# Rescheduling the hand-synchronised pipeline: a later step for the sum, scale and product stages, with downstream stages and tail moved to match

A Trainium2 kernel in raw Bass, reviewed for correctness before it was run.

## The reference

~~~python
import numpy as np
import jax
import jax.numpy as jnp
def _softmax(x, axis=-1):
    return jax.nn.softmax(x, axis=axis)
def _gelu(x):
    return jax.nn.gelu(x, approximate=True)
def _silu(x):
    return jax.nn.silu(x)
def _sigmoid(x):
    return jax.nn.sigmoid(x)
def _layernorm(x, axis=-1, eps=1e-05):
    m = jnp.mean(x, axis=axis, keepdims=True)
    v = jnp.var(x, axis=axis, keepdims=True)
    return (x - m) / jnp.sqrt(v + eps)
def _scatter_add(tgt, idx, src, axis=0):
    return tgt.at[idx].add(src)
def _segment_sum(src, seg, n):
    return jax.ops.segment_sum(src, seg, n)
kernel_name = 'mk_dlrm_tower_d1_rec_r8_f7c4b3'
def setup_inputs(seed: int=0):
    np.random.seed(seed)
    _w = jnp.asarray
    def _rec_inputs():
        import jax
        import jax.numpy as jnp
        _tk = jax.random.key(seed)
        ids = jnp.stack([jax.random.randint(jax.random.fold_in(_tk, 200 + f), (2048,), 0, v, jnp.int32) for f, v in enumerate([12500, 1250, 125000, 12500, 1000, 12500, 1000, 12500, 125000, 1000, 1000, 1000, 1000, 125000, 12500, 1250, 1000, 1250, 1250, 12500, 12500, 1000, 12500, 1000, 1250, 1250])], axis=1)
        tbl_0 = 0.05 * jax.random.normal(jax.random.fold_in(_tk, 500 + 0), (12500, 64), jnp.float32)
        tbl_1 = 0.05 * jax.random.normal(jax.random.fold_in(_tk, 500 + 1), (1250, 64), jnp.float32)
        tbl_2 = 0.05 * jax.random.normal(jax.random.fold_in(_tk, 500 + 2), (125000, 64), jnp.float32)
        tbl_3 = 0.05 * jax.random.normal(jax.random.fold_in(_tk, 500 + 3), (12500, 64), jnp.float32)
        tbl_4 = 0.05 * jax.random.normal(jax.random.fold_in(_tk, 500 + 4), (1000, 64), jnp.float32)
        tbl_5 = 0.05 * jax.random.normal(jax.random.fold_in(_tk, 500 + 5), (12500, 64), jnp.float32)
        tbl_6 = 0.05 * jax.random.normal(jax.random.fold_in(_tk, 500 + 6), (1000, 64), jnp.float32)
        tbl_7 = 0.05 * jax.random.normal(jax.random.fold_in(_tk, 500 + 7), (12500, 64), jnp.float32)
        tbl_8 = 0.05 * jax.random.normal(jax.random.fold_in(_tk, 500 + 8), (125000, 64), jnp.float32)
        tbl_9 = 0.05 * jax.random.normal(jax.random.fold_in(_tk, 500 + 9), (1000, 64), jnp.float32)
        tbl_10 = 0.05 * jax.random.normal(jax.random.fold_in(_tk, 500 + 10), (1000, 64), jnp.float32)
        tbl_11 = 0.05 * jax.random.normal(jax.random.fold_in(_tk, 500 + 11), (1000, 64), jnp.float32)
        tbl_12 = 0.05 * jax.random.normal(jax.random.fold_in(_tk, 500 + 12), (1000, 64), jnp.float32)
        tbl_13 = 0.05 * jax.random.normal(jax.random.fold_in(_tk, 500 + 13), (125000, 64), jnp.float32)
        tbl_14 = 0.05 * jax.random.normal(jax.random.fold_in(_tk, 500 + 14), (12500, 64), jnp.float32)
        tbl_15 = 0.05 * jax.random.normal(jax.random.fold_in(_tk, 500 + 15), (1250, 64), jnp.float32)
        tbl_16 = 0.05 * jax.random.normal(jax.random.fold_in(_tk, 500 + 16), (1000, 64), jnp.float32)
        tbl_17 = 0.05 * jax.random.normal(jax.random.fold_in(_tk, 500 + 17), (1250, 64), jnp.float32)
        tbl_18 = 0.05 * jax.random.normal(jax.random.fold_in(_tk, 500 + 18), (1250, 64), jnp.float32)
        tbl_19 = 0.05 * jax.random.normal(jax.random.fold_in(_tk, 500 + 19), (12500, 64), jnp.float32)
        tbl_20 = 0.05 * jax.random.normal(jax.random.fold_in(_tk, 500 + 20), (12500, 64), jnp.float32)
        tbl_21 = 0.05 * jax.random.normal(jax.random.fold_in(_tk, 500 + 21), (1000, 64), jnp.float32)
        tbl_22 = 0.05 * jax.random.normal(jax.random.fold_in(_tk, 500 + 22), (12500, 64), jnp.float32)
        tbl_23 = 0.05 * jax.random.normal(jax.random.fold_in(_tk, 500 + 23), (1000, 64), jnp.float32)
        tbl_24 = 0.05 * jax.random.normal(jax.random.fold_in(_tk, 500 + 24), (1250, 64), jnp.float32)
        tbl_25 = 0.05 * jax.random.normal(jax.random.fold_in(_tk, 500 + 25), (1250, 64), jnp.float32)
        _rk = jax.random.fold_in(_tk, 7)
        r_dense_t = 7.22013e-05 + 1.00017 * jax.random.normal(jax.random.fold_in(_rk, 101), (2048, 256), jnp.float32)
        W_top1 = 0.0360844 * jax.random.normal(jax.random.fold_in(_tk, 801), (768, 512), jnp.float32)
        W_top2 = 0.0441942 * jax.random.normal(jax.random.fold_in(_tk, 802), (512, 256), jnp.float32)
        W_top3 = 0.0625 * jax.random.normal(jax.random.fold_in(_tk, 803), (256, 1), jnp.float32)
        b_top1 = jnp.zeros((512,), jnp.float32)
        b_top2 = jnp.zeros((256,), jnp.float32)
        return (r_dense_t, ids, tbl_0, tbl_1, tbl_2, tbl_3, tbl_4, tbl_5, tbl_6, tbl_7, tbl_8, tbl_9, tbl_10, tbl_11, tbl_12, tbl_13, tbl_14, tbl_15, tbl_16, tbl_17, tbl_18, tbl_19, tbl_20, tbl_21, tbl_22, tbl_23, tbl_24, tbl_25, W_top1, b_top1, W_top2, b_top2, W_top3)
    r_dense_t, ids, tbl_0, tbl_1, tbl_2, tbl_3, tbl_4, tbl_5, tbl_6, tbl_7, tbl_8, tbl_9, tbl_10, tbl_11, tbl_12, tbl_13, tbl_14, tbl_15, tbl_16, tbl_17, tbl_18, tbl_19, tbl_20, tbl_21, tbl_22, tbl_23, tbl_24, tbl_25, W_top1, b_top1, W_top2, b_top2, W_top3 = _rec_inputs()
    def _L0_rec_setup():
        import jax, jax.numpy as jnp
        import numpy as np
        EPS = 1e-05
        NI = 33
        TRIL_I, TRIL_J = np.tril_indices(NI, k=-1)
        def layer_norm(x, g, b):
            m = jnp.mean(x, axis=-1, keepdims=True)
            v = jnp.mean(jnp.square(x - m), axis=-1, keepdims=True)
            return (x - m) * jax.lax.rsqrt(v + EPS) * g + b
        key = jax.random.key(seed)
        ks = jax.random.split(key, 8)
        B, D_DENSE, N_SP, D_SP = (4096, 256, 26, 64)
        E, PROJ, MAXD, NFLAT = (128, 32, 512, 528)
        dense_t = jax.random.normal(ks[0], (B, D_DENSE), dtype=jnp.float32)
        sparse_t = jax.random.normal(ks[1], (B, N_SP, D_SP), dtype=jnp.float32)
        Wd = jax.random.normal(ks[2], (E, D_DENSE), dtype=jnp.float32) / np.sqrt(D_DENSE)
        Ws = jax.random.normal(ks[3], (E, D_SP), dtype=jnp.float32) / np.sqrt(D_SP)
        Wsi = jax.random.normal(ks[4], (PROJ, N_SP), dtype=jnp.float32) / np.sqrt(N_SP)
        Wl = jax.random.normal(ks[5], (MAXD, NFLAT), dtype=jnp.float32) / np.sqrt(NFLAT)
        gd = jnp.ones((E,), jnp.float32)
        bd = jnp.zeros((E,), jnp.float32)
        gs = jnp.ones((E,), jnp.float32)
        bs = jnp.zeros((E,), jnp.float32)
        gsi = jnp.ones((PROJ,), jnp.float32)
        bsi = jnp.zeros((PROJ,), jnp.float32)
        gl = jnp.ones((MAXD,), jnp.float32)
        bl = jnp.zeros((MAXD,), jnp.float32)
        return {'dense_t': dense_t, 'sparse_t': sparse_t, 'Wd': Wd, 'gd': gd, 'bd': bd, 'Ws': Ws, 'gs': gs, 'bs': bs, 'Wsi': Wsi, 'gsi': gsi, 'bsi': bsi, 'Wl': Wl, 'gl': gl, 'bl': bl, 'dims_in_use': 384}
    _L0_rec_all = _L0_rec_setup()
    _L0_rec_in = {k: v for k, v in _L0_rec_all.items() if k in ('Wd', 'gd', 'bd', 'Ws', 'gs', 'bs', 'Wsi', 'gsi', 'bsi', 'Wl', 'gl', 'bl')}
    del _L0_rec_all
    return {'r_dense_t': r_dense_t, 'ids': ids, 'tbl_0': tbl_0, 'tbl_1': tbl_1, 'tbl_2': tbl_2, 'tbl_3': tbl_3, 'tbl_4': tbl_4, 'tbl_5': tbl_5, 'tbl_6': tbl_6, 'tbl_7': tbl_7, 'tbl_8': tbl_8, 'tbl_9': tbl_9, 'tbl_10': tbl_10, 'tbl_11': tbl_11, 'tbl_12': tbl_12, 'tbl_13': tbl_13, 'tbl_14': tbl_14, 'tbl_15': tbl_15, 'tbl_16': tbl_16, 'tbl_17': tbl_17, 'tbl_18': tbl_18, 'tbl_19': tbl_19, 'tbl_20': tbl_20, 'tbl_21': tbl_21, 'tbl_22': tbl_22, 'tbl_23': tbl_23, 'tbl_24': tbl_24, 'tbl_25': tbl_25, 'W_top1': W_top1, 'b_top1': b_top1, 'W_top2': W_top2, 'b_top2': b_top2, 'W_top3': W_top3, 'L0_rec_Wd': _L0_rec_in['Wd'], 'L0_rec_gd': _L0_rec_in['gd'], 'L0_rec_bd': _L0_rec_in['bd'], 'L0_rec_Ws': _L0_rec_in['Ws'], 'L0_rec_gs': _L0_rec_in['gs'], 'L0_rec_bs': _L0_rec_in['bs'], 'L0_rec_Wsi': _L0_rec_in['Wsi'], 'L0_rec_gsi': _L0_rec_in['gsi'], 'L0_rec_bsi': _L0_rec_in['bsi'], 'L0_rec_Wl': _L0_rec_in['Wl'], 'L0_rec_gl': _L0_rec_in['gl'], 'L0_rec_bl': _L0_rec_in['bl']}
def reference(r_dense_t, ids, tbl_0, tbl_1, tbl_2, tbl_3, tbl_4, tbl_5, tbl_6, tbl_7, tbl_8, tbl_9, tbl_10, tbl_11, tbl_12, tbl_13, tbl_14, tbl_15, tbl_16, tbl_17, tbl_18, tbl_19, tbl_20, tbl_21, tbl_22, tbl_23, tbl_24, tbl_25, W_top1, b_top1, W_top2, b_top2, W_top3, L0_rec_Wd, L0_rec_gd, L0_rec_bd, L0_rec_Ws, L0_rec_gs, L0_rec_bs, L0_rec_Wsi, L0_rec_gsi, L0_rec_bsi, L0_rec_Wl, L0_rec_gl, L0_rec_bl):
    import jax
    import jax.numpy as jnp
    def _L0_rec_ref(dense_t, sparse_t, Wd, gd, bd, Ws, gs, bs, Wsi, gsi, bsi, Wl, gl, bl, dims_in_use):
        import jax, jax.numpy as jnp
        import numpy as np
        EPS = 1e-05
        NI = 33
        TRIL_I, TRIL_J = np.tril_indices(NI, k=-1)
        def layer_norm(x, g, b):
            m = jnp.mean(x, axis=-1, keepdims=True)
            v = jnp.mean(jnp.square(x - m), axis=-1, keepdims=True)
            return (x - m) * jax.lax.rsqrt(v + EPS) * g + b
        x = layer_norm(dense_t @ Wd.T, gd, bd)
        y = layer_norm(jnp.einsum('bnd,ed->bne', sparse_t, Ws), gs, bs)
        y = jnp.einsum('bne,pn->bep', y, Wsi)
        y = layer_norm(y, gsi, bsi)
        y = jnp.swapaxes(y, 1, 2)
        T = jnp.concatenate([x[:, None, :], y], axis=1)
        Z = jnp.einsum('bnd,bmd->bnm', T, T)
        Zflat = Z[:, TRIL_I, TRIL_J]
        out = layer_norm(Zflat @ Wl.T, gl, bl)
        maxd = out.shape[-1]
        mask = (jnp.arange(maxd) < dims_in_use).astype(out.dtype)
        return out * mask
    e = jnp.stack([tbl_0[ids[:, 0]], tbl_1[ids[:, 1]], tbl_2[ids[:, 2]], tbl_3[ids[:, 3]], tbl_4[ids[:, 4]], tbl_5[ids[:, 5]], tbl_6[ids[:, 6]], tbl_7[ids[:, 7]], tbl_8[ids[:, 8]], tbl_9[ids[:, 9]], tbl_10[ids[:, 10]], tbl_11[ids[:, 11]], tbl_12[ids[:, 12]], tbl_13[ids[:, 13]], tbl_14[ids[:, 14]], tbl_15[ids[:, 15]], tbl_16[ids[:, 16]], tbl_17[ids[:, 17]], tbl_18[ids[:, 18]], tbl_19[ids[:, 19]], tbl_20[ids[:, 20]], tbl_21[ids[:, 21]], tbl_22[ids[:, 22]], tbl_23[ids[:, 23]], tbl_24[ids[:, 24]], tbl_25[ids[:, 25]]], axis=1)
    z = _L0_rec_ref(r_dense_t, e, L0_rec_Wd, L0_rec_gd, L0_rec_bd, L0_rec_Ws, L0_rec_gs, L0_rec_bs, L0_rec_Wsi, L0_rec_gsi, L0_rec_bsi, L0_rec_Wl, L0_rec_gl, L0_rec_bl, 384)
    z = z.reshape(z.shape[0], -1)
    h = jnp.concatenate([z, r_dense_t], axis=1)
    h = jnp.maximum(h @ W_top1 + b_top1, 0.0)
    h = jnp.maximum(h @ W_top2 + b_top2, 0.0)
    y = h @ W_top3
    return y
_drawn_inputs = setup_inputs
def setup_inputs(seed=0):
    import zlib
    import numpy as np
    out = dict(_drawn_inputs(seed))
    spreads = {'b_top1': (0.0, 0.1),
     'b_top2': (0.0, 0.1),
     'L0_rec_gd': (1.0, 0.6),
     'L0_rec_bd': (0.0, 0.8),
     'L0_rec_gs': (1.0, 0.6),
     'L0_rec_bs': (0.0, 0.1),
     'L0_rec_gsi': (1.0, 0.2),
     'L0_rec_bsi': (0.0, 0.1),
     'L0_rec_gl': (1.0, 0.2),
     'L0_rec_bl': (0.0, 0.1)}
    factors = {}
    for name, (base, spread) in spreads.items():
        noise = np.random.default_rng([zlib.crc32(name.encode()), seed]).standard_normal(out[name].shape)
        drawn = base * np.exp(spread * noise) if base else spread * noise
        out[name] = jnp.asarray(drawn.astype(out[name].dtype))
    for name, factor in factors.items():
        out[name] = (out[name] * factor).astype(out[name].dtype)
    return out
~~~

## The kernel before

This version passed the check below.

Parts that the change does not touch are left out, as marked.

~~~python
from contextlib import ExitStack
import numpy as np
import concourse.bass as bass
from concourse import mybir
F32 = mybir.dt.float32
I32 = mybir.dt.int32
ALU = mybir.AluOpType
ACT = mybir.ActivationFunctionType
AX = mybir.AxisListType
P = 128
B = 2048
NS = 26
D = 64
E = 128
PR = 32
MAXD = 512
KEEP = 384
DD = 256
H1, H2 = 512, 256
EPS = 1e-5
UNIT = 128
NU = B // UNIT
BLK = 64
TILES = BLK * NS // P
COLS = 2 * D
SUP = 256
NSUP = B // SUP
GRP = 16
ZC = PR + 2
C0 = 2
CZ = C0 + ZC
SLOTS = 6
SPAN = ((0, 11, 2, 2), (11, 23, 4, 2), (23, 32, 6, 0))
BASE = (0, 22, 70)
QS = 8
KT1 = (KEEP + DD) // P
EB = 3
DB = 4
GROUPS = ((0, 4), (4, 7), (7, 10), (10, 13))
PIECES = ((0, 2), (2, 4), (4, 6))
HALVES = ((0, 2), (2, 4)), ((4, 6), (6, 7)), ((7, 9), (9, 10)), ((10, 12), (12, 13))
WIDE = 2
TILE = PR * WIDE
ROUNDS = ((0, 4), (4, 8))
NR = len(ROUNDS)
def first_sample(t):
    return P * t // NS
def mix_pieces(h):
    out = []
    for t in range(GRP * NS * h // P, (GRP * NS * (h + 1) - 1) // P + 1):
        lo = max(GRP * h, first_sample(t))
        hi = min(GRP * (h + 1) - 1, (P * t + P - 1) // NS)
        out.append((t, lo, hi - lo + 1))
    return out
TURN_AT, GRAM_AT, SCALE_AT, MIX_AT, PROJ_AT, CHAIN_AT, PROD_AT, ZOUT_AT = 1, 1, 1, 2, 2, 2, 3, 3
XCOL_AT, SUMCOL_AT, MOVE_AT, FLAT_AT, TURNZ_AT, GAINZ_AT = 2, 3, 6, 8, 11, 12
TOP1_AT, TOP2_AT, TOP3_AT = (17, 18, 19), 23, 24
LAST = NSUP - 1
TAIL = 8 * LAST + 7
LAST1_AT, LAST2_AT, LAST3_AT = (TAIL + 6, TAIL + 7), (TAIL + 7, TAIL + 8), (TAIL + 8, TAIL + 9)
RELU1_AT, RELU2_AT = (TAIL + 7, TAIL + 8), (TAIL + 8, TAIL + 9)
STEPS = TAIL + 11
def chunk(s, lag):
    c = s - lag
    return (c // 4, c % 4) if 0 <= c < 4 * NU else None
def unit(s, lag):
    c = s - lag
    return c // 4 if c >= 0 and c % 4 == 0 and c // 4 < NU else None
def sup(s, lag):
    c = s - lag
    return c // 8 if c >= 0 and c % 8 == 0 and c // 8 < NSUP else None
def x_of(s, part):
    if s == part:
        return 0
    i = sup(s, part - 4)
    return i if i else None
def top1_of(s, part):
    if s == TAIL + (3, 3, 4)[part]:
        return LAST - 1
    j = sup(s, TOP1_AT[part])
    return j if j is not None and j < LAST - 1 else None
def top2_of(s):
    if s == TAIL + 5:
        return LAST - 1
    j = sup(s, TOP2_AT)
    return j if j is not None and j < LAST - 1 else None
def top3_of(s):
    if s == TAIL + 6:
        return LAST - 1
    j = sup(s, TOP3_AT)
    return j if j is not None and j < LAST - 1 else None
def col_of(s, lag):
    if s == lag:
        return 0
    u = unit(s, lag - 1)
    return u if u else None
def flat_of(s):
    if s > TAIL:
        return {TAIL + 1: (NU - 2, (0,)), TAIL + 2: (NU - 2, (1, 2)), TAIL + 5: (NU - 1, (0, 1, 2))}.get(s)
    for piece in range(3):
        u = unit(s, FLAT_AT + piece)
        if u is not None:
            return u, (piece,)
    return None
def turn_z_of(s):
    if s > TAIL:
        return {TAIL + 3: NU - 2, TAIL + 6: NU - 1}.get(s)
    return unit(s, TURNZ_AT)
def gains_z_of(s):
    if s > TAIL + 1:
        return {TAIL + 5: NU - 2, TAIL + 7: NU - 1}.get(s)
    return unit(s, GAINZ_AT)
def half_of(s, steps):
    return steps.index(s) if s in steps else None
def dlrm(nc, x_in, out):
    with ExitStack() as ctx:
        def sb(name, shape, dt=F32):
            return ctx.enter_context(nc.sbuf_tensor(name, shape, dt))
        def ps(name):
            return ctx.enter_context(nc.psum_tensor(name, [P, 512], F32))
        def sem(name):
            return ctx.enter_context(nc.semaphore(name))
        ids = sb("ids", [P, NU * 2 * TILES], I32)
        row0 = sb("row0", [P, 2 * TILES], I32)
        eye = sb("eye", [P, P])
        ones = sb("ones", [P, P])
        epsc = sb("epsc", [P, 1])
        wt2 = sb("wt2", [P, E])
        gsb = sb("gsb", [P, E])
        wc2 = sb("wc2", [P, P])
        gram_w = sb("gram_w", [P, P])
        proj = sb("proj", [P, E])
        mixrows = sb("mixrows", [P, TILES, PR])
        mixmask = sb("mixmask", [P, TILES, 6])
        mix_w = sb("mix_w", [P, TILES, 6, PR])
        cvec = sb("cvec", [P, PR])
        biasc = sb("biasc", [P, PR])
        small = sb("small", [P, 24])
        vecs = sb("vecs", [P, 21])
        gscol, gdcol, bdcol, gpcol, bpcol = (vecs[:, c:c + 1] for c in range(5))
        bscol, growcol = vecs[:, 5:6], vecs[:, 20:21]
        glc, blc = vecs[:, 6:9], vecs[:, 9:12]
        b1c, b2c, w3c = vecs[:, 12:16], vecs[:, 16:18], vecs[:, 18:20]
        gq = sb("gq", [P, SLOTS])
        bq = sb("bq", [P, QS])
        wdt = sb("wdt", [P, 2, E])
        wz = sb("wz", [P, SLOTS, MAXD])
        w1 = sb("w1", [P, KT1, H1])
        w2 = sb("w2", [P, 4, H2])
        sel = sb("sel", [P, 4, P])
        emb = sb("emb", [P, EB, TILES, COLS])
        embt = sb("embt", [P, 2, 512])
# ... lines 153 to 169 left out
        zn = sb("zn", [P, KEEP])
        part = sb("part", [P, MAXD])
        hst = sb("hst", [P, 6])
        hmv = sb("hmv", [P, 2])
# ... lines 174 to 195 left out
        turned, embt_ok, grammed, prod_ok = sem("turned"), sem("embt_ok"), sem("grammed"), sem("prod_ok")
        var_ok, vclip_ok, std_ok, rstd_ok, scaled = (
            sem("var_ok"), sem("vclip_ok"), sem("std_ok"), sem("rstd_ok"), sem("scaled"))
        mixed, u_ok, projected = sem("mixed"), sem("u_ok"), sem("projected")
        y_ok, sq_ok, ssum_ok, sstd_ok, srs_ok, t_ok = (
            sem("y_ok"), sem("sq_ok"), sem("ssum_ok"), sem("sstd_ok"), sem("srs_ok"), sem("t_ok"))
        xcol_ok, z_done, zc_ok, sumcol_ok = sem("xcol_ok"), sem("z_done"), sem("zc_ok"), sem("sumcol_ok")
        zs_in, zr_ok = [sem("zs_in0"), sem("zs_in1")], sem("zr_ok")
        flat_done, hst_ok, hmv_ok, hstd_ok, hrs_ok, zn_ok = (
            sem("flat_done"), sem("hst_ok"), sem("hmv_ok"), sem("hstd_ok"), sem("hrs_ok"), sem("zn_ok"))
        znt_done, zt_ok = sem("znt_done"), sem("zt_ok")
        top1_done, h1_ok = sem("top1_done"), sem("h1_ok")
        last_done = sem("last_done")
        top2_done, h2_ok, top3_done, y_out = sem("top2_done"), sem("h2_ok"), sem("top3_done"), sem("y_out")
        x_done, xst_ok, xmv_ok, xstd_ok, xrs_ok, xn_ok, xt_done, xs_ok, sx_done, sx_ok = (
            sem("x_done"), sem("xst_ok"), sem("xmv_ok"), sem("xstd_ok"), sem("xrs_ok"), sem("xn_ok"),
            sem("xt_done"), sem("xs_ok"), sem("sx_done"), sem("sx_ok"))
        stored = sem("stored")
        N_SMALL = 9
        N_LATE = 6
        def after(eng, s, value):
            if value > 0:
                eng.wait_ge(s, value)
        def rows_from(b, j, part):
            v0, v1, rows, col = SPAN[part]
            low = TILE * (j // WIDE) + j % WIDE + WIDE * v0
            return zbig[low:low + WIDE * (v1 - v0 - 1) + 1:WIDE, b, j % WIDE, col:col + SLOTS * rows, :]
        def rows_to(j, part):
            v0, v1, rows, col = SPAN[part]
            return zs[BASE[part]:BASE[part] + (v1 - v0) * rows, j]
        block = ctx.enter_context(nc.Block())
        @block.gpsimd
        def _(pool):
            pool.wait_ge(ids_ok, 1)
            for u in range(NU):
                e = u % EB
                for c in range(4):
                    after(pool, mixed, 4 * (u - EB) + min(c + 2, 4))
                    after(pool, turned, 4 * u + c - 1)
                    for part, (t0, t1) in enumerate(HALVES[c]):
                        if part == 1:
                            after(pool, z_done, NR * (4 * u + c - 4) + 1)
                        for t in range(t0, t1):
                            for a in range(2):
                                col = 2 * TILES * u + 2 * t + a
                                pool.indirect_dma_start(
                                    emb[:, e, t, D * a:D * a + D], None, x_in["tables"],
                                    bass.IndirectOffsetOnAxis(ap=ids[:, col:col + 1], axis=0),
                                ).then_inc(emb_in[e][c], 16)
        @block.sync
        def _(sp):
            def load_dense(i):
                after(sp, top1_done, 2 * (i - DB) + 2)
                sp.dma_start(dense[:, i % DB, :, :], x_in["dense"][:, :, SUP * i:SUP * i + SUP]
                             ).then_inc(dense_in[i % DB], 16)
            sp.dma_start(ids[:, :], x_in["ids"]).then_inc(ld_ids, 16)
            sp.dma_start(row0[:, :], x_in["row0"]).then_inc(ld_ids, 16)
            sp.dma_start(wt2[0:D, :], x_in["wst"]).then_inc(ld_small, 16)
            sp.dma_start(wt2[D:P, :], x_in["wst"]).then_inc(ld_small, 16)
            sp.dma_start(eye[:, :], x_in["eye"]).then_inc(ld_small, 16)
            sp.dma_start(gsb[:, :], x_in["gs"].partition_broadcast(P)).then_inc(ld_small, 16)
            sp.dma_start(vecs[:, :], x_in["vecs"]).then_inc(ld_small, 16)
            sp.dma_start(wdt[:, :, :], x_in["wdt"]).then_inc(ld_small, 16)
            sp.dma_start(mixrows[:, :, :], x_in["mixrows"]).then_inc(ld_small, 16)
            sp.dma_start(mixmask[:, :, :], x_in["mixmask"]).then_inc(ld_small, 16)
            sp.dma_start(wsib, x_in["wsi"].partition_broadcast(P)).then_inc(ld_small, 16)
            load_dense(0)
            sp.dma_start(wfull[:, :, :], x_in["wfull"]).then_inc(ld_late, 16)
            sp.dma_start(bq[:, :], x_in["bq"]).then_inc(ld_late, 16)
            sp.dma_start(wz[:, :, :], x_in["wrows"]).then_inc(ld_late, 16)
            sp.dma_start(gq[:, :], x_in["gq"]).then_inc(ld_late, 16)
            sp.dma_start(wx, x_in["wx"]).then_inc(ld_late, 16)
            sp.dma_start(sel[:, :, :], x_in["sel"]).then_inc(ld_late, 16)
            for i in range(1, DB):
                load_dense(i)
            sp.dma_start(w1[:, :, :], x_in["w1"]).then_inc(ld_mlp, 16)
            sp.dma_start(w2[:, :, :], x_in["w2"]).then_inc(ld_mlp, 16)
            def move_products(u):
                sp.wait_ge(zc_ok, 4 * NR * (u + 1))
                sp.wait_ge(sumcol_ok, u + 1)
                after(sp, zr_ok, u)
                for j in range(4 if u < NU - 1 else 2):
                    for part in range(3):
                        sp.dma_start(rows_to(j, part), rows_from(u % 2, j, part)).then_inc(zs_in[u % 2], 16)
            for s in range(STEPS):
                u = unit(s, MOVE_AT)
                if u is not None:
                    move_products(u)
                i = sup(s, TOP2_AT)
                if i is not None and i + DB < NSUP:
                    load_dense(i + DB)
            sp.wait_ge(stored, 16 * NSUP)
        @block.tensor
        def _(pe):
            pe.wait_ge(pre_v, 3)
            pe.transpose(bank_t[:, 0:P], wt2[:, :], eye[:, :]).then_inc(pre_p, 1)
            pe.wait_ge(pre_a, 1)
            pe.matmul(bank_u[:, 0:D], wc2[:, :], wc2[:, 0:D], start=True, stop=True).then_inc(pre_p, 1)
            pe.wait_ge(pre_a, 3)
            def turn(u, k):
                e, (t0, t1) = u % EB, GROUPS[k]
                pe.wait_ge(emb_in[e][k], 16 * 2 * (t1 - t0) * (u // EB + 1))
                after(pe, embt_ok, 4 * u + k)
                after(pe, zc_ok, NR * (4 * u + k - 2))
                for t in range(t0, t1):
                    mm = pe.transpose(bank_t[:, P * (t - t0):P * (t - t0) + P], emb[:, e, t, :], eye[:, :])
                mm.then_inc(turned, 1)
            def gram(u, k):
                t0, t1 = GROUPS[k]
                pe.wait_ge(embt_ok, 4 * u + k + 1)
                after(pe, scaled, 4 * u + k)
                for t in range(t0, t1):
                    o = P * (t - t0)
                    mm = pe.matmul(bank_g[:, o:o + P], embt[:, k % 2, o:o + P], gram_w[:, :],
                                   start=True, stop=True)
                mm.then_inc(grammed, 1)
            def mix(u, h):
                e = u % EB
                pieces = mix_pieces(h)
                if u == 0 and h == 0:
                    pe.wait_ge(pre_v, 9)
                pe.wait_ge(scaled, 4 * u + h + 1)
                after(pe, u_ok, 4 * u + h)
                for c, (t, lo, cnt) in enumerate(pieces):
                    o = PR * (lo - GRP * h)
                    w0 = PR * (lo - first_sample(t))
                    mm = pe.matmul(
                        bank_u[:, o:o + PR * cnt], emb[:, e, t, :],
                        mix_w[:, t, :, :].rearrange("p s v -> p (s v)")[:, w0:w0 + PR * cnt],
                        start=(c == 0), stop=(c == len(pieces) - 1), skip_group_check=True)
                mm.then_inc(mixed, 1)
            def project(u, h):
                pe.wait_ge(u_ok, 4 * u + h + 1)
                after(pe, y_ok, 2 * (4 * u + h))
                for a in range(2):
                    q = slice(D * a, D * a + D)
                    mm = pe.matmul(bank_y[a][:, :], proj[q, :], us[q, h % 2, :], start=True, stop=True)
                mm.then_inc(projected, 1)
            def products(u, h, i):
                if i == 0:
                    pe.wait_ge(t_ok, 4 * u + h + 1)
                    pe.wait_ge(xcol_ok, u + 1)
                after(pe, zc_ok, NR * (4 * u + h))
                o_bank = (bank_z, bank_t)[i]
                g0, g1 = ROUNDS[i]
                for g in range(g0, g1):
                    for q in range(4 // WIDE):
                        o = ZC * WIDE * (g - g0)
                        some = tt[:, u % 2, 4 // WIDE * (8 * h + g) + q, :, :].rearrange("p c w -> p (c w)")
                        mm = pe.matmul(o_bank[TILE * q:TILE * q + TILE, o:o + ZC * WIDE],
                                       some[:, C0 * WIDE:ZC * WIDE], some, start=True, stop=True)
                mm.then_inc(z_done, 1)
            def flat(u, piece):
                s0, s1 = PIECES[piece]
# ... lines 350 to 380 left out
            def open_last():
                pe.wait_ge(y_ok, 8 * NU)
                pe.wait_ge(zc_ok, 4 * NR * NU)
                for c in range(4):
                    for t in (3, 4):
                        pe.matmul(last_banks[c][:, 0:UNIT], w1[:, t, P * c:P * c + P],
                                  dense[:, LAST % DB, t - 3, UNIT:2 * UNIT], start=(t == 3), stop=False)
            def last1(a):
                cols = slice(UNIT * a, UNIT * a + UNIT)
                pe.wait_ge(zt_ok, NU - 1 + a)
                if a == 0:
                    pe.wait_ge(scaled, 4 * NU)
                for c in range(4):
                    if a == 0:
# ... lines 395 to 404 left out
            def last2(a):
# ... lines 406 to 410 left out
                else:
                    pe.wait_ge(zt_ok, NU)
                for c in range(2):
                    for t in range(4):
# ... lines 415 to 417 left out
            def last3(a):
                cols = slice(UNIT * a, UNIT * a + UNIT)
                pe.wait_ge(h2_ok, LAST + 1 + a)
                pe.wait_ge(t_ok, 4 * NU)
                pe.wait_ge(zc_ok, 4 * NR * NU)
                for c in range(2):
                    mm = pe.matmul(bank_z[0:1, cols], w3c[:, c:c + 1], h2[:, c, cols],
# ... lines 425 to 459 left out
            def late(s):
                if s == 4:
                    pe.wait_ge(late_v, 2)
                    pe.matmul(bank_h[:, :], sel[:, 0, :], part[:, :], start=True, stop=True).then_inc(late_p, 1)
                if s == 5:
                    pe.wait_ge(late_v, 4)
                    pe.matmul(bank_h[:, :], sel[:, 1, :], part[:, :], start=True, stop=True).then_inc(late_p, 1)
                if s == 6:
                    pe.wait_ge(late_v, 5)
                    pe.matmul(bank_h[:, :], sel[:, 2, :], part[:, :], start=True, stop=True).then_inc(late_p, 1)
                if s == 7:
                    pe.wait_ge(late_v, 6)
                    pe.matmul(bank_h[:, :], sel[:, 3, :], wx, start=True, stop=True).then_inc(late_p, 1)
            for s in range(STEPS):
                c = chunk(s, TURN_AT)
                if c:
                    turn(*c)
                c = chunk(s, MIX_AT)
                if c:
                    mix(*c)
                c = chunk(s, GRAM_AT)
                if c:
                    gram(*c)
                c = chunk(s, PROJ_AT)
                if c:
                    project(*c)
                pd = chunk(s, PROD_AT)
                if pd:
                    products(*pd, 0)
                    products(*pd, 1)
                for piece in range(3):
                    j = top1_of(s, piece)
                    if j is not None:
                        top1(j, piece)
                uf = flat_of(s)
                if uf:
                    for piece in uf[1]:
                        flat(uf[0], piece)
                j = top2_of(s)
                if j is not None:
                    top2(j)
                if s == TAIL + 5:
                    open_last()
                i = x_of(s, 0)
                if i is not None:
                    dense_x(i)
                i = x_of(s, 1)
                if i is not None:
                    turn_x(i)
                i = x_of(s, 2)
                if i is not None:
                    sum_x(i)
                u = turn_z_of(s)
                if u is not None:
                    turn_z(u)
                j = top3_of(s)
                if j is not None:
                    top3(j)
                a = half_of(s, LAST1_AT)
                if a is not None:
                    last1(a)
                a = half_of(s, LAST2_AT)
                if a is not None:
                    last2(a)
                a = half_of(s, LAST3_AT)
                if a is not None:
                    last3(a)
                late(s)
        @block.scalar
        def _(act):
            A = nc.scalar.activation
            act.wait_ge(pre_p, 1)
            act.copy(wc2[:, :], bank_t[:, 0:P]).then_inc(pre_a, 1)
            act.wait_ge(pre_p, 2)
            act.wait_ge(ones_ok, 1)
            act.mul(gram_w[0:D, 0:D], bank_u[0:D, 0:D], 1.0 / E).then_inc(pre_a, 1)
            act.mul(gram_w[D:P, D:P], bank_u[D:P, 0:D], 1.0 / E).then_inc(pre_a, 1)
            def rows_out(u, k):
                act.wait_ge(turned, 4 * u + k + 1)
                after(act, grammed, 4 * u + k - 1)
                w = P * (GROUPS[k][1] - GROUPS[k][0])
                act.copy(embt[:, k % 2, 0:w], bank_t[:, 0:w]).then_inc(embt_ok, 1)
            def root_e(u, k):
                act.wait_ge(vclip_ok, 4 * u + k + 1)
                c = slice(2 * GROUPS[k][0], 2 * GROUPS[k][1])
                A(std[:, c], var[:, c], ACT.Sqrt).then_inc(std_ok, 1)
            def mixed_out(u, h):
                act.wait_ge(mixed, 4 * u + h + 1)
                after(act, projected, 4 * u + h - 1)
# ... lines 549 to 561 left out
            def products_out(u, h, i):
                act.wait_ge(z_done, NR * (4 * u + h) + i + 1)
                if h == 0 and i == 0:
                    after(act, zs_in[u % 2], 12 * 16 * (u // 2))
                g0, g1 = ROUNDS[i]
                act.copy(zbig[:, u % 2, :, C0:CZ, 8 * h + g0:8 * h + g1],
                         (bank_z, bank_t)[i][:, 0:ZC * WIDE * (g1 - g0)].rearrange("p (g c w) -> p w c g", c=ZC, w=WIDE)
                         ).then_inc(zc_ok, 1)
            def z_rows(u):
                act.wait_ge(zs_in[u % 2], 12 * 16 * (u // 2 + 1))
# ... lines 572 to 574 left out
            def xcol(u):
                act.wait_ge(xs_ok, u // 2 + 1)
                after(act, z_done, 4 * NR * (u - 1))
                act.copy(tt[:, u % 2, :, 0, :],
                         xs[:, UNIT * (u % 2):UNIT * (u % 2) + UNIT].rearrange("p (q w) -> p q w", w=WIDE)
# ... lines 580 to 630 left out
                    ins = A(h1[:, c, cols], o, ACT.Relu, bias=b1c[:, c:c + 1])
                ins.then_inc(h1_ok, 1)
            def last_relu2(a):
                cols = slice(UNIT * a, UNIT * a + UNIT)
                act.wait_ge(top2_done, LAST + 1 + a)
                act.wait_ge(top3_done, LAST)
                o = bank_h if a else bank_m
                for c in range(2):
                    ins = A(h2[:, c, cols], o[:, UNIT * c:UNIT * c + UNIT], ACT.Relu, bias=b2c[:, c:c + 1])
                ins.then_inc(h2_ok, 1)
            def last_store():
                act.wait_ge(top3_done, LAST + 2)
                act.wait_ge(stored, 16 * LAST)
                act.copy(yrow[:, :], bank_z[0:1, 0:SUP]).then_inc(y_out, 1)
                act.wait_ge(y_out, LAST + 1)
                act.dma_start(out[:, SUP * LAST:SUP * LAST + SUP], yrow[:, :]).then_inc(stored, 16)
            def move_rest():
                act.wait_ge(zc_ok, 4 * NR * NU)
                act.wait_ge(sumcol_ok, NU)
                act.wait_ge(zr_ok, NU - 1)
                for j in range(2, 4):
                    for part in range(3):
                        act.dma_start(rows_to(j, part), rows_from((NU - 1) % 2, j, part)
                                      ).then_inc(zs_in[(NU - 1) % 2], 16)
            def relu2(j):
                act.wait_ge(top2_done, j + 1)
                after(act, top3_done, j)
                for c in range(2):
                    ins = A(h2[:, c, :], bank_m[:, SUP * c:SUP * c + SUP], ACT.Relu,
                            bias=b2c[:, c:c + 1])
                ins.then_inc(h2_ok, 1)
            def store_y(j):
                act.wait_ge(top3_done, j + 1)
                after(act, stored, 16 * j)
                act.copy(yrow[:, :], bank_m[0:1, 0:SUP]).then_inc(y_out, 1)
                act.wait_ge(y_out, j + 1)
                act.dma_start(out[:, SUP * j:SUP * j + SUP], yrow[:, :]).then_inc(stored, 16)
            for s in range(STEPS):
                c = chunk(s, GRAM_AT)
                if c:
                    rows_out(*c)
                c = chunk(s - 1, CHAIN_AT)
                if c:
                    root_s(*c)
                c = chunk(s, PROJ_AT)
                if c:
                    mixed_out(*c)
                u = unit(s - 2, MOVE_AT)
                if u is not None:
                    z_rows(u)
                u = gains_z_of(s)
                if u is not None and u != NU - 2:
                    gains_z(u)
                j = top1_of(s, 2)
                if j is not None:
                    relu1(j, 0)
                j = top1_of(s - 1, 2)
                if j is not None:
                    relu1(j, 1)
                j = top2_of(s - 1)
                if j is not None:
                    relu2(j)
                j = top3_of(s - 1)
                if j is not None:
                    store_y(j)
                a = half_of(s, RELU1_AT)
                if a is not None:
                    last_relu1(a)
                a = half_of(s, RELU2_AT)
                if a is not None:
                    last_relu2(a)
                if s == TAIL + 10:
                    last_store()
                i = x_of(s - 1, 1)
                if i is not None:
                    gains_x(i)
                i = x_of(s - 1, 2)
                if i is not None:
                    sum_x_out(i)
                u = turn_z_of(s)
                if u is not None:
                    root_h(u)
                i = x_of(s, 1)
                if i is not None:
                    root_x(i)
                pj, se, pd = chunk(s, CHAIN_AT), chunk(s, SCALE_AT), chunk(s, ZOUT_AT)
                if se:
                    root_e(*se)
                if pd:
                    products_out(*pd, 0)
                    products_out(*pd, 1)
                if pj:
                    squares(*pj, 0)
                    squares(*pj, 1)
                if pd == (NU - 1, 3):
                    move_rest()
                u = col_of(s, XCOL_AT)
                if u is not None:
                    xcol(u)
                u = col_of(s, SUMCOL_AT)
                if u is not None:
                    place_sum_x(u)
                if gains_z_of(s) == NU - 2:
                    gains_z(NU - 2)
        @block.vector
        def _(dve):
            TT = dve.tensor_tensor
            dve.memset(epsc[:, :], EPS)
            dve.memset(ones[:, :], 1.0)
            dve.memset(gram_w[:, :], 0.0)
            dve.memset(zs[:, :, :, :], 0.0)
            dve.memset(zbig[:, :, :, 1, :], 1.0)
            dve.memset(tt[:, :, :, 1, :], 1.0).then_inc(ones_ok, 1)
            dve.wait_ge(ld_ids, 32)
            drawn = ids[:, :].rearrange("p (u c) -> p u c", c=2 * TILES)
            TT(drawn, drawn,
               row0[:, :].unsqueeze(1).broadcast_to([P, NU, 2 * TILES]), ALU.add).then_inc(ids_ok, 1)
            dve.wait_ge(ld_small, 16 * N_SMALL)
            dve.wait_ge(ones_ok, 1)
# ... lines 750 to 774 left out
            def late(s):
                if s == 3:
                    dve.wait_ge(ld_late, 16 * N_LATE)
                    dve.tensor_scalar(part[:, :], wfull[:, 0, :], bq[:, 0:1], None, ALU.mult).then_inc(part_ok, 1)
                    for q in range(1, QS):
                        dve.wait_ge(part_ok, q)
                        dve.scalar_tensor_tensor(out=part[:, :], in0=wfull[:, q, :], scalar=bq[:, q:q + 1],
                                                 in1=part[:, :], op0=ALU.mult, op1=ALU.add).then_inc(part_ok, 1)
                    dve.wait_ge(part_ok, QS)
                    dve.tensor_scalar(small[:, 18:19], bpcol, E / 2.0, None, ALU.mult).then_inc(late_v, 1)
# ... lines 785 to 820 left out
            def add_bias(u, h):
                dve.wait_ge(projected, 4 * u + h + 1)
                if h == 0:
                    after(dve, z_done, 4 * NR * (u - 1))
                if u == 0 and h == 0:
                    dve.wait_ge(pre_v, 10)
                n = GRP // WIDE
                for a in range(2):
                    q0 = n * (2 * h + a)
                    TT(tt[:, u % 2, q0:q0 + n, C0:ZC, :],
                       bank_y[a][:, :].rearrange("p (q w v) -> p q v w", w=WIDE, v=PR),
                       biasc[:, :].unsqueeze(1).unsqueeze(3).broadcast_to([P, n, PR, WIDE]), ALU.add
                       ).then_inc(y_ok, 1)
            def sum_s(u, h):
                dve.wait_ge(sq_ok, 2 * (4 * u + h) + 2)
                dve.tensor_reduce(ssum[:, h % 2, :], sq[:, :, :], AX.X, ALU.add).then_inc(ssum_ok, 1)
            def scale_t(u, h):
                dve.wait_ge(sstd_ok, 4 * u + h + 1)
                after(dve, zc_ok, NR * (4 * u + h))
                srs = bank_z[:, 512 - 2 * GRP:512]
                dve.reciprocal(srs, sstd[:, h % 2, :]).then_inc(srs_ok, 1)
                dve.wait_ge(srs_ok, 4 * u + h + 1)
                n = 2 * GRP // WIDE
                y = tt[:, u % 2, n * h:n * h + n, C0:ZC, :]
                TT(y, y, srs.rearrange("p (q w) -> p q w", w=WIDE).unsqueeze(2).broadcast_to([P, n, PR, WIDE]),
                   ALU.mult).then_inc(t_ok, 1)
            def stats_x(i):
                dve.wait_ge(x_done, i + 1)
                for a in range(2):
                    ins = dve.bn_stats(xst[:, a, :], bank_m[:, E * a:E * a + E])
                ins.then_inc(xst_ok, 1)
                dve.wait_ge(xst_ok, i + 1)
                for a in range(2):
                    ins = dve.bn_aggr(xmv[:, a, :], xst[:, a, :])
                ins.then_inc(xmv_ok, 1)
            def norm_x(i):
                dve.wait_ge(xstd_ok, i + 1)
                dve.reciprocal(xrs[:, :], xstd[:, :]).then_inc(xrs_ok, 1)
                dve.wait_ge(xrs_ok, i + 1)
                after(dve, xt_done, i)
                for a in range(2):
                    dve.tensor_scalar(xb[:, a, :], bank_m[:, E * a:E * a + E], xmv[:, a, 0:1], xrs[:, a:a + 1],
                                      ALU.subtract, ALU.mult).then_inc(xn_ok, 1)
            def stats_h(u):
                dve.wait_ge(flat_done, u + 1)
                dve.bn_stats(hst[:, :], bank_h[:, :]).then_inc(hst_ok, 1)
                dve.wait_ge(hst_ok, u + 1)
                dve.bn_aggr(hmv[:, :], hst[:, :]).then_inc(hmv_ok, 1)
            def norm_h(u):
                dve.wait_ge(hstd_ok, u + 1)
                dve.reciprocal(hrs[:, :], hstd[:, :]).then_inc(hrs_ok, 1)
                dve.wait_ge(hrs_ok, u + 1)
                after(dve, znt_done, u)
                dve.tensor_scalar(zn[:, :], bank_h[:, 0:KEEP], hmv[:, 0:1], hrs[:, :],
                                  ALU.subtract, ALU.mult).then_inc(zn_ok, 1)
            for s in range(STEPS):
                c = chunk(s - 1, CHAIN_AT)
                if c:
                    scale_t(*c)
                late(s)
                u = turn_z_of(s)
                if u is not None:
                    stats_h(u)
                i = x_of(s, 1)
                if i is not None:
                    stats_x(i)
                pj, se = chunk(s, CHAIN_AT), chunk(s, SCALE_AT)
                if se:
                    times_e(*se)
                    reduce_e(*se)
                if u is not None:
                    norm_h(u)
                if i is not None:
                    norm_x(i)
                if pj:
                    add_bias(*pj)
                if se:
                    scale_e(*se)
                if pj:
                    sum_s(*pj)
def order():
    g, j = np.divmod(np.arange(UNIT), 4)
    return (UNIT * np.arange(NU)[:, None] + 32 * j + g).reshape(-1)
def kernel(**inputs):
    import concourse.bacc as bacc
    from concourse.bass_utils import run_bass_kernel_spmd
    g = {k: np.asarray(v) for k, v in inputs.items()}
    tables = [g[f"tbl_{f}"] for f in range(NS)]
    at = order()
    by_unit = g["ids"][at].reshape(NU, 4, 2, GRP, NS).transpose(0, 2, 1, 3, 4)
    row = np.arange(BLK * NS).reshape(TILES, P).T
    starts = np.concatenate([[0], np.cumsum([t.shape[0] for t in tables])[:-1]]).astype(np.int32)
    first = np.array([first_sample(t) for t in range(TILES)])
    p, q = np.meshgrid(np.arange(PR), np.arange(PR), indexing="ij")
    hi, lo = np.maximum(p, q) + 1, np.minimum(p, q) + 1
    wl = np.concatenate([g["L0_rec_Wl"], np.zeros((MAXD, 1), np.float32)], axis=1).T
    pair = np.where(p == q, wl.shape[0] - 1, hi * (hi - 1) // 2 + lo)
    wfull = wl[pair].reshape(PR, 4, QS, MAXD).transpose(1, 0, 2, 3).reshape(P, QS, MAXD)
    vec = np.concatenate([np.repeat(np.arange(v0, v1), rows) for v0, v1, rows, _ in SPAN])
    run = np.concatenate([np.tile(np.arange(rows), v1 - v0) for v0, v1, rows, _ in SPAN])
    col0 = np.concatenate([np.full((v1 - v0) * rows, c) for v0, v1, rows, c in SPAN])
    spare = P - len(vec)
    vec, run, col0 = (np.concatenate([a, np.full(spare, x)])[:, None] for a, x in ((vec, 0), (run, 0), (col0, 99)))
    col = col0 + SLOTS * run + np.arange(SLOTS)[None, :]
    other = np.clip(col - 4, 0, PR - 1)
    mixed = (col >= 4) & (col - 4 < vec)
    none = wl.shape[0] - 1
    of_x = np.arange(PR) * (np.arange(PR) + 1) // 2
    wrows = wl[np.where(mixed, pair[vec, other], np.where(col == 2, of_x[vec], none))]
    gq = np.where(mixed, g["L0_rec_gsi"][other], np.float32(1.0))
    wx = np.zeros((P, MAXD), np.float32)
    wx[0:PR] = wl[of_x]
    sel = np.zeros((P, 4, P), np.float32)
    for v in range(PR):
        part = [v0 <= v < v1 for v0, v1, _, _ in SPAN].index(True)
        sel[v::PR, 0 if part == 2 else 1, BASE[part] + (v - SPAN[part][0]) * SPAN[part][2]] = 1.0
        sel[v::PR, 2, BASE[2]] = 1.0
        sel[v, 3, BASE[2]] = 1.0
    dense_t = g["r_dense_t"].T
    w1 = g["W_top1"]
    w1 = np.concatenate([w1[0:KEEP], w1[MAXD:MAXD + DD]], axis=0)
# ... lines 942 to 945 left out
    def four(v):
        return np.tile(v, 4)[:, None]
# ... lines 948 to 954 left out
    arrays = {
        "tables": np.concatenate(tables, axis=0),
        "ids": by_unit.reshape(NU, 2, TILES, P).transpose(3, 0, 2, 1).reshape(P, NU * 2 * TILES),
        "row0": np.repeat(starts[row % NS], 2, axis=1),
        "eye": np.eye(P, dtype=np.float32),
# ... lines 960 to 979 left out
    for name, a in arrays.items():
        a = np.ascontiguousarray(a)
        feed[f"in_{name}"] = a
        aps[name] = nc.dram_tensor(f"in_{name}", a.shape, mybir.dt.from_np(a.dtype), kind="ExternalInput").ap()
    out = nc.dram_tensor("out_y", (1, B), F32, kind="ExternalOutput").ap()
# ... lines 985 to 988 left out
~~~

## The change

The change gives the second normalisation chain (squares, sum, root, scale) one more pipeline step, so that no engine waits inside a step for a result another engine has only just begun. On VectorE, `sum_s` moves from the end of its step to the start of the next, and `scale_t` runs one step later. The products and everything after them (moves, flat, transposes, top layers, dense branch, tail) shift by one step. ScalarE issues `mixed_out` before `root_s`, so that TensorE's projection is not held up, and the lag constants in the `z_done` and `zc_ok` waits follow the new distance.

~~~diff
--- before.py
+++ after.py
@@ -51,16 +51,16 @@
         lo = max(GRP * h, first_sample(t))
         hi = min(GRP * (h + 1) - 1, (P * t + P - 1) // NS)
         out.append((t, lo, hi - lo + 1))
     return out
-TURN_AT, GRAM_AT, SCALE_AT, MIX_AT, PROJ_AT, CHAIN_AT, PROD_AT, ZOUT_AT = 1, 1, 1, 2, 2, 2, 3, 3
-XCOL_AT, SUMCOL_AT, MOVE_AT, FLAT_AT, TURNZ_AT, GAINZ_AT = 2, 3, 6, 8, 11, 12
-TOP1_AT, TOP2_AT, TOP3_AT = (17, 18, 19), 23, 24
+TURN_AT, GRAM_AT, SCALE_AT, MIX_AT, PROJ_AT, CHAIN_AT, PROD_AT, ZOUT_AT = 1, 1, 1, 2, 2, 2, 4, 4
+XCOL_AT, SUMCOL_AT, MOVE_AT, FLAT_AT, TURNZ_AT, GAINZ_AT = 3, 4, 7, 9, 12, 13
+TOP1_AT, TOP2_AT, TOP3_AT = (18, 19, 20), 24, 25
 LAST = NSUP - 1
 TAIL = 8 * LAST + 7
-LAST1_AT, LAST2_AT, LAST3_AT = (TAIL + 6, TAIL + 7), (TAIL + 7, TAIL + 8), (TAIL + 8, TAIL + 9)
-RELU1_AT, RELU2_AT = (TAIL + 7, TAIL + 8), (TAIL + 8, TAIL + 9)
-STEPS = TAIL + 11
+LAST1_AT, LAST2_AT, LAST3_AT = (TAIL + 7, TAIL + 8), (TAIL + 8, TAIL + 9), (TAIL + 9, TAIL + 10)
+RELU1_AT, RELU2_AT = (TAIL + 8, TAIL + 9), (TAIL + 9, TAIL + 10)
+STEPS = TAIL + 12
 def chunk(s, lag):
     c = s - lag
     return (c // 4, c % 4) if 0 <= c < 4 * NU else None
 def unit(s, lag):
@@ -71,22 +71,22 @@
     return c // 8 if c >= 0 and c % 8 == 0 and c // 8 < NSUP else None
 def x_of(s, part):
     if s == part:
         return 0
-    i = sup(s, part - 4)
+    i = sup(s, part - 3)
     return i if i else None
 def top1_of(s, part):
-    if s == TAIL + (3, 3, 4)[part]:
+    if s == TAIL + (4, 4, 5)[part]:
         return LAST - 1
     j = sup(s, TOP1_AT[part])
     return j if j is not None and j < LAST - 1 else None
 def top2_of(s):
-    if s == TAIL + 5:
+    if s == TAIL + 6:
         return LAST - 1
     j = sup(s, TOP2_AT)
     return j if j is not None and j < LAST - 1 else None
 def top3_of(s):
-    if s == TAIL + 6:
+    if s == TAIL + 7:
         return LAST - 1
     j = sup(s, TOP3_AT)
     return j if j is not None and j < LAST - 1 else None
 def col_of(s, lag):
@@ -95,21 +95,21 @@
     u = unit(s, lag - 1)
     return u if u else None
 def flat_of(s):
     if s > TAIL:
-        return {TAIL + 1: (NU - 2, (0,)), TAIL + 2: (NU - 2, (1, 2)), TAIL + 5: (NU - 1, (0, 1, 2))}.get(s)
+        return {TAIL + 2: (NU - 2, (0,)), TAIL + 3: (NU - 2, (1, 2)), TAIL + 6: (NU - 1, (0, 1, 2))}.get(s)
     for piece in range(3):
         u = unit(s, FLAT_AT + piece)
         if u is not None:
             return u, (piece,)
     return None
 def turn_z_of(s):
-    if s > TAIL:
-        return {TAIL + 3: NU - 2, TAIL + 6: NU - 1}.get(s)
+    if s > TAIL + 1:
+        return {TAIL + 4: NU - 2, TAIL + 7: NU - 1}.get(s)
     return unit(s, TURNZ_AT)
 def gains_z_of(s):
-    if s > TAIL + 1:
-        return {TAIL + 5: NU - 2, TAIL + 7: NU - 1}.get(s)
+    if s > TAIL + 2:
+        return {TAIL + 6: NU - 2, TAIL + 8: NU - 1}.get(s)
     return unit(s, GAINZ_AT)
 def half_of(s, steps):
     return steps.index(s) if s in steps else None
 def dlrm(nc, x_in, out):
@@ -233,9 +233,9 @@
                     after(pool, mixed, 4 * (u - EB) + min(c + 2, 4))
                     after(pool, turned, 4 * u + c - 1)
                     for part, (t0, t1) in enumerate(HALVES[c]):
                         if part == 1:
-                            after(pool, z_done, NR * (4 * u + c - 4) + 1)
+                            after(pool, z_done, NR * (4 * u + c - 5) + 1)
                         for t in range(t0, t1):
                             for a in range(2):
                                 col = 2 * TILES * u + 2 * t + a
                                 pool.indirect_dma_start(
@@ -295,9 +295,9 @@
             def turn(u, k):
                 e, (t0, t1) = u % EB, GROUPS[k]
                 pe.wait_ge(emb_in[e][k], 16 * 2 * (t1 - t0) * (u // EB + 1))
                 after(pe, embt_ok, 4 * u + k)
-                after(pe, zc_ok, NR * (4 * u + k - 2))
+                after(pe, zc_ok, NR * (4 * u + k - 3))
                 for t in range(t0, t1):
                     mm = pe.transpose(bank_t[:, P * (t - t0):P * (t - t0) + P], emb[:, e, t, :], eye[:, :])
                 mm.then_inc(turned, 1)
             def gram(u, k):
@@ -497,9 +497,9 @@
                         flat(uf[0], piece)
                 j = top2_of(s)
                 if j is not None:
                     top2(j)
-                if s == TAIL + 5:
+                if s == TAIL + 6:
                     open_last()
                 i = x_of(s, 0)
                 if i is not None:
                     dense_x(i)
@@ -668,14 +668,14 @@
             for s in range(STEPS):
                 c = chunk(s, GRAM_AT)
                 if c:
                     rows_out(*c)
+                c = chunk(s, PROJ_AT)
+                if c:
+                    mixed_out(*c)
                 c = chunk(s - 1, CHAIN_AT)
                 if c:
                     root_s(*c)
-                c = chunk(s, PROJ_AT)
-                if c:
-                    mixed_out(*c)
                 u = unit(s - 2, MOVE_AT)
                 if u is not None:
                     z_rows(u)
                 u = gains_z_of(s)
@@ -698,9 +698,9 @@
                     last_relu1(a)
                 a = half_of(s, RELU2_AT)
                 if a is not None:
                     last_relu2(a)
-                if s == TAIL + 10:
+                if s == TAIL + 11:
                     last_store()
                 i = x_of(s - 1, 1)
                 if i is not None:
                     gains_x(i)
@@ -873,11 +873,14 @@
                 after(dve, znt_done, u)
                 dve.tensor_scalar(zn[:, :], bank_h[:, 0:KEEP], hmv[:, 0:1], hrs[:, :],
                                   ALU.subtract, ALU.mult).then_inc(zn_ok, 1)
             for s in range(STEPS):
+                c = chunk(s - 2, CHAIN_AT)
+                if c:
+                    scale_t(*c)
                 c = chunk(s - 1, CHAIN_AT)
                 if c:
-                    scale_t(*c)
+                    sum_s(*c)
                 late(s)
                 u = turn_z_of(s)
                 if u is not None:
                     stats_h(u)
@@ -895,10 +898,8 @@
                 if pj:
                     add_bias(*pj)
                 if se:
                     scale_e(*se)
-                if pj:
-                    sum_s(*pj)
 def order():
     g, j = np.divmod(np.arange(UNIT), 4)
     return (UNIT * np.arange(NU)[:, None] + 32 * j + g).reshape(-1)
 def kernel(**inputs):
~~~

## The check

The check is the build for the chip, then a run in the instruction-level simulator with its race detector on. The run must end, and the outputs must be finite and agree with the reference within bounds. The ways it can end:

A. it passes
B. a data race: two accesses to the same memory (SBUF, PSUM or DRAM) that nothing orders, a PSUM bank conflict among them
C. a semaphore race: a wait that different increments can meet, or an increment or clear that is not ordered with a wait and can change what the wait sees
D. deadlock or hang: instructions wait on each other for ever, whether the build finds the cycle, the simulator stops, or the run times out
E. NaN or inf turns up in an output or on the way
F. wrong values: finite, but they differ from the reference by more than the check allows
G. a read of memory that was never written or still holds another tile's data, or an access out of bounds
H. the build refuses the kernel: no space, an operand or instruction that the hardware rules do not allow, or a check of the builder such as low-precision accumulation
I. the chip stops the program with an error

## The review, before the run

Notation: chunk c = 4u+h. At step s the new order is:
- PE: turn(s-1), mix(s-2), gram(s-1), project(s-2), products(s-4).
- ACT: rows_out(s-1), mixed_out(s-2), root_s(s-3), root_e(s-1), products_out(s-4), squares(s-2).
- DVE: scale_t(s-4), sum_s(s-3), times_e/reduce_e(s-1), add_bias(s-2), scale_e(s-1).

**bank_t (highest risk).** Transposes and product round 1 share it. Before turn(c) at PE step c+1, the last products issued are chunk c-4, at step c. The wait `zc_ok, NR * (4 * u + k - 3)` requires chunks 0..c-4 drained, which is exact. In the other direction, products(s-4) follows gram(s-1). That gram waited `embt_ok, 4 * u + k + 1`, so rows_out has already emptied the bank. The PSUM page of the Trainium skill says two engines in one bank and quadrant collide whatever the address, so a lag one too small would matter. It is not too small.

**bank_z.** scale_t(c) keeps its reciprocal in columns 480..511, and products use columns 0..271. scale_t waits `zc_ok, NR * (4 * u + h)`, so products_out(c-1) is finished. products(c) waits `t_ok, 4 * u + h + 1`. All three engines are serialised.

**sq (one buffer).** squares(c) is at ACT step c+2, after root_s(c-1) in the same step. root_s(c-1) needs sum_s(c-1) finished, so ACT program order protects sq even if the omitted body of `squares` has no wait of its own. Swapping mixed_out and root_s keeps this.

**ssum and sstd (two slots).** sum_s(c) follows scale_t(c-1), which waited `sstd_ok` ≥ c. So root_s(c-2) has read its ssum slot. root_s(c) needs sum_s(c), which follows the reciprocal of scale_t(c-1), already waited for through `srs_ok`. So sstd from c-2 is free. The order scale_t, then sum_s, is what makes this hold.

**tt (two units).** add_bias(u,0) at step 4u+2 waits `z_done` ≥ 8(u-1), meaning products through chunk 4u-5, at PE step 4u-1. xcol(u) at ACT step 4u+2 has the same wait. products(4u) at step 4u+4 needs that xcol. For u=0, xcol is at step 3 and products at step 4.

**Deadlock.** scale_t(s-4) needs only ACT step s-1 (root_s(s-4), products_out(s-5)). sum_s(s-3) needs squares(s-3) from ACT step s-1. root_s(s-3) then needs only the start of DVE step s, and products(s-4) likewise. Pool's second half for chunk C waits for products(C-5), at PE step C-1, while turn(C) is at step C+1. No cycle appears.

**Dense branch.** For i ≥ 1 it moves to 8i-3, 8i-2 and 8i-1. gains_x(i) at ACT step 8i-1 follows xcol(2i-1) at 8i-2. The spacing from top1, top2 and top3 is unchanged, so the order of bank_m uses is unchanged. SP still issues load_dense(i+4) between the moves of units 4+2i and 5+2i.

**Tail (TAIL = 63).**
- Flat of unit 13 runs at 61..63, unit 14 at 65/66, unit 15 at 69.
- turn_z runs at 64, 67, 70; the new `TAIL + 1` bound admits 64.
- gains_z runs at 65, 69, 71; `TAIL + 2` admits 65.
- Regular top1 ends with j=5 at 58..60, then j=6 at 67, 67, 68.
- move_rest is at 67, before z_rows(15) at 69. The last store is at 74, and STEPS = 75 includes it.

No unit is lost or repeated.

**Least trusted.** The fixed `late` steps did not move, while turn_x(1) moved from step 5 to 6. PE waits there for norm_x, which follows DVE late(6). It would hang only if DVE late(6) waited for PE late(6). The visible `late_v` thresholds (2, 4, 5, 6) fit DVE reading each result one step later, and a same-step wait at step 5 would already have hung the old version. flat(0) moves from 8 to 9, away from the setup.

Shapes, operands, uninitialised reads and arithmetic are untouched.

A 92%, B 3%, C 0.5%, D 3%, E 0.3%, F 0.6%, G 0.3%, H 0.2%, I 0.1%.

Forecast: A.

## The result

The version passed the check. It also gave the right result on a Trainium2 chip.

## An earlier try

An earlier version of this change deadlocked:

~~~text
DeadlockException: Deadlock detected!
simulate(): machine quiescent with 35 timeline(s) still parked — deadlock:
  core 0 I-1560: parked on SemWait { wait: SyncWait { sync_type: semaphore, id: 148, ant_name: Some("zc_ok"), wait_mode: sem_ge_imm, wait_value: Some(40), wait_reg: None }, receive_overhead_ns: 0 }
  core 0 I-2598: parked on DeviceAcquire { device: Engine { engine: PE, component: WAIT_STAGE }, role: OTHER, parts: DeviceParts { mask: 65535, mode: 0 } }
  core 0 I-2598: parked on SemWait { wait: SyncWait { sync_type: semaphore, id: 162, ant_name: Some("h1_ok"), wait_mode: sem_ge_imm, wait_value: Some(2), wait_reg: None }, receive_overhead_ns: 29 }
  core 0 I-2599: parked on DeviceAcquire { device: Engine { engine: PE, component: WAIT_STAGE }, role: OTHER, parts: DeviceParts { mask: 65535, mode: 0 } }
  core 0 I-2600: parked on DeviceAcquire { device: Engine { engine: PE, component: WAIT_STAGE }, role: OTHER, parts: DeviceParts { mask: 65535, mode: 0 } }
  core 0 I-2601: parked on DeviceAcquire { device: Engine { engine: PE, component: WAIT_STAGE }, role: OTHER, parts: DeviceParts { mask: 65535, mode: 0 } }
[cut]
~~~

From that version to this one:

~~~diff
--- before.py
+++ after.py
@@ -47,38 +47,38 @@
     return P * t // NS
 def mix_pieces(h):
     out = []
     for t in range(GRP * NS * h // P, (GRP * NS * (h + 1) - 1) // P + 1):
         lo = max(GRP * h, first_sample(t))
         hi = min(GRP * (h + 1) - 1, (P * t + P - 1) // NS)
         out.append((t, lo, hi - lo + 1))
     return out
 TURN_AT, GRAM_AT, SCALE_AT, MIX_AT, PROJ_AT, CHAIN_AT, PROD_AT, ZOUT_AT = 1, 1, 1, 2, 2, 2, 4, 4
-XCOL_AT, SUMCOL_AT, MOVE_AT, FLAT_AT, TURNZ_AT, GAINZ_AT = 2, 3, 7, 9, 12, 13
+XCOL_AT, SUMCOL_AT, MOVE_AT, FLAT_AT, TURNZ_AT, GAINZ_AT = 3, 4, 7, 9, 12, 13
 TOP1_AT, TOP2_AT, TOP3_AT = (18, 19, 20), 24, 25
 LAST = NSUP - 1
 TAIL = 8 * LAST + 7
 LAST1_AT, LAST2_AT, LAST3_AT = (TAIL + 7, TAIL + 8), (TAIL + 8, TAIL + 9), (TAIL + 9, TAIL + 10)
 RELU1_AT, RELU2_AT = (TAIL + 8, TAIL + 9), (TAIL + 9, TAIL + 10)
 STEPS = TAIL + 12
 def chunk(s, lag):
     c = s - lag
     return (c // 4, c % 4) if 0 <= c < 4 * NU else None
 def unit(s, lag):
     c = s - lag
     return c // 4 if c >= 0 and c % 4 == 0 and c // 4 < NU else None
 def sup(s, lag):
     c = s - lag
     return c // 8 if c >= 0 and c % 8 == 0 and c // 8 < NSUP else None
 def x_of(s, part):
     if s == part:
         return 0
-    i = sup(s, part - 4)
+    i = sup(s, part - 3)
     return i if i else None
 def top1_of(s, part):
     if s == TAIL + (4, 4, 5)[part]:
         return LAST - 1
     j = sup(s, TOP1_AT[part])
     return j if j is not None and j < LAST - 1 else None
 def top2_of(s):
     if s == TAIL + 6:
         return LAST - 1
~~~

## Which parts matter

Each of these was run through the same check:

- the change without its part at lines 55 to 78 (from `TURN_AT, GRAM_AT, SCALE_AT, MIX_AT, PROJ_AT, CHAIN_AT, PROD_AT, ZOUT_A`) of the kernel before: failed with a data race ("PsumBankConflict: PSUM bank conflict (core 0): Activation READ(bank_t) and the earlier PE WRITE(bank_t) both use PSUM bank 0, partitions 0-31, and nothing orders them: the earlier instruction is PE instruction #60 and engine Activation is only synchronized with PE instructions through #57. Two engines may not access one 2048-byte PSUM bank within the same 32-partition quadrant at the same time, reads included and whether or not their bytes overlap (here partitions 0-127 on PE and 0-127 on Activation): the bank is one single-ported RAM per partition and t")
- the change without its part at lines 83 to 88 (from `if s == TAIL + 5:`) of the kernel before: passed the check
- the change without its part at lines 99 to 237 (from `return {TAIL + 1: (NU - 2, (0,)), TAIL + 2: (NU - 2, (1, 2)), TAIL + 5`) of the kernel before: deadlocked ("DeadlockException: Deadlock detected! / simulate(): machine quiescent with 7 timeline(s) still parked — deadlock: /   core 0 I-1734: parked on SemWait { wait: SyncWait { sync_type: semaphore, id: 148, ant_name: Some("zc_ok"), wait_mode: sem_ge_imm, wait_value: Some(128), wait_reg: None }, receive_overhead_ns: 0 }")

## Why

Chunk c = 4u+h throughout. The change holds because the lag constants in the waits, the downstream steps and the tail tables follow the later product step closely enough that no wait is too loose or circular. Three places carry the risk.

**bank_t.** Transposes and product round 1 share this bank. With `PROD_AT` = 4, turn(c) runs at PE step c+1, and the last products issued before it, at step c, are those of chunk c-4. The wait `after(pe, zc_ok, NR * (4 * u + k - 3))` asks for exactly chunks 0..c-4 to be drained.
- The run without lines 55 to 78 shows one mismatch. Products return to a lag of 3 while the wait stays at c-3, so chunk c-3 may still be in the bank when turn(c) writes. The simulator reported an unordered "Activation READ(bank_t) and the earlier PE WRITE(bank_t)".
- The gap from PE instruction #57 to #60 fits the three transposes of turn(3), the first turn for which the looser wait drops from 2 to nothing. The count of earlier PE instructions is not visible, so this is inferred.
- The opposite slip, lag 4 with the old `- 2`, is not run. By code order turn(c) would wait for products(c-3), which PE issues later in the same step, so PE would wait on itself.

**Dense branch against top1.** ACT runs the second half of relu1 one step after top1's last piece (`j = top1_of(s - 1, 2)`).
- In the earlier try, top1(0, 2) fell on step 20 and `sup(s, part - 4)` put dense_x(3) on step 20 too, later in PE order. The dump has PE work parked on h1_ok at 2.
- The holder would be relu1(0, 1) at ACT step 21. ACT starts that step with rows_out(20), which waits for `turned`. turn(20) is at PE step 21, behind the parked dense_x(3). That closes the cycle.
- The parked zc_ok at 40 fits SP's move_products(4), which needs chunks 0..19 out.
- With `part - 3`, dense_x(3) is at step 21. The PE work of step 21 that ACT needs before relu1(0, 1), namely turn(20) and mix(19), then precedes it in PE order.
- The body of dense_x is left out, so its h1_ok wait is inferred. The fix also moved `XCOL_AT` and `SUMCOL_AT`; their share is not separated.

**Tail.** `TURNZ_AT` = 12 puts turn_z(13) at step 64 = TAIL + 1, and `GAINZ_AT` = 13 puts gains_z(13) at 65. The new bounds `if s > TAIL + 1:` and `if s > TAIL + 2:` admit them.
- Without lines 99 to 237, which also takes Pool's wait back to `- 4`, the old bounds drop both calls. stats_h(13) is dropped as well, so stats_h(14) raises hst_ok only to 14 and then waits for 15 at `dve.wait_ge(hst_ok, u + 1)`. DVE would stop before scale_t(63), products(63) would never run, and zc_ok could not reach the 128 that the dump shows awaited.
- The old flat_of also places flat(14) one step ahead of z_rows(14), which may stop PE sooner. That depends on lines left out, and the run does not tell which comes first.
- Without lines 83 to 88 the kernel still passed. Moving top2 and top3 of the last-but-one block is therefore not needed to pass the check.

**sq, ssum, sstd.** squares(c) follows root_s(c-1) in ACT order. sum_s(c) and root_s(c) come after scale_t(c-2), which waited for sstd_ok and srs_ok. Both two-slot buffers are free by then.

The ScalarE swap, the DVE move, Pool's `- 5`, `open_last` and `last_store` were not run separately.

## On a chip

The right result on a Trainium2 chip is reported, and nothing shown says how many runs it covers. By the PSUM page of the Trainium skill, a bank collision can return wrong data near the edge of the overlap even when no error is raised, so the bank_t and bank_z orders rest on the semaphore waits in the code more than on a clean run.

## The review in hindsight

The forecast was right. Two steps decided it. One was counting bank_t's lag against the new product step ("It is not too small"), which the run without lines 55 to 78 confirms. The other was noting that the dense branch's "spacing from top1, top2 and top3 is unchanged", which is the relation the earlier try appears to have broken. The tail arithmetic, with turn_z at 64 admitted by `TAIL + 1`, also matches the deadlock seen when that part was left out.

Two weaknesses are real. The review says of ssum and sstd that "The order scale_t, then sum_s, is what makes this hold". That is too strong. With the two swapped, sum_s(c) would still follow scale_t(c-2), which waited for sstd_ok at c-1 and for srs_ok, so both slots would be free anyway.

The place named as least trusted was the fixed `late` steps, and no run shown failed there. The tighter place was dense_x one step behind top1's last piece. The review settled it in one sentence and did not trace relu1's second half one step later, behind rows_out.

## What to carry to other kernels

When a stage of a hand-synchronised pipeline moves by a step, recompute every lag constant in a wait on that stage's semaphores. In the runs here a wait too loose by one chunk gave a PSUM bank conflict. For every branch that shares a buffer with the shifted stages, check whether it must move too, and trace its waits in code order against the other engine's next step. Recheck the bounds of special-cased tail tables too: a bound left one step short can drop a call, and a semaphore that counts calls then stays short.
